# A change to a kernel

A Trainium2 kernel in raw Bass. Each change is traced through the code before it is run; then its result is given, and at the end why.

## The inputs

From the reference program:

~~~python
kernel_name = 'mk_decoder_preln_d2_seqx_r4_1b1cef'
~~~

The reference program's inputs, by name, type and shape:

~~~text
x: float32 [4, 512, 512]
ctx_1024: float32 [4, 512, 256]
L0_attn_Wq: float32 [512, 256]
L0_attn_Wk: float32 [512, 256]
L0_attn_Wkg1: float32 [512, 16]
L0_attn_Wkg2: float32 [16, 256]
L0_attn_bkg2: float32 [256]
L0_attn_Wv: float32 [512, 512]
L0_attn_Wg: float32 [512, 512]
L0_attn_bg: float32 [512]
L0_attn_Wo: float32 [512, 512]
L0_attn_ln1_w: float32 [512]
L0_attn_ln2_w: float32 [512]
L0_attn_W1: float32 [512, 1408]
L0_attn_W3: float32 [512, 1408]
L0_attn_W2: float32 [1408, 512]
L0_xattn_Wq: float32 [128, 256]
L0_xattn_bq: float32 [128]
L0_xattn_Wk: float32 [128, 256]
L0_xattn_bk: float32 [128]
L0_ffn_Wr: float32 [32, 512]
L0_ffn_U: float32 [32, 512, 16]
L0_ffn_V: float32 [32, 16, 512]
L0_ffn_attr: float32 [32, 32]
L0_ffn_Wa: float32 [1, 32]
L1_attn_Wq: float32 [512, 2048]
L1_attn_Wk: float32 [512, 2048]
L1_attn_Wv: float32 [512, 2048]
L1_attn_conv_q_w: float32 [2048, 4]
L1_attn_conv_k_w: float32 [2048, 4]
L1_attn_conv_v_w: float32 [2048, 4]
L1_attn_A_log: float32 [1, 1, 16, 1]
L1_attn_Wfa: float32 [512, 128]
L1_attn_Wfb: float32 [128, 2048]
L1_attn_dt_bias: float32 [2048]
L1_attn_Wb: float32 [512, 16]
L1_attn_Wga: float32 [512, 128]
L1_attn_Wgb: float32 [128, 2048]
L1_attn_o_norm_w: float32 [128]
L1_attn_Wo: float32 [2048, 512]
L1_xattn_Wq: float32 [512, 512]
L1_xattn_bq: float32 [512]
L1_xattn_Wk: float32 [256, 512]
L1_xattn_bk: float32 [512]
L1_xattn_Wv: float32 [256, 512]
L1_xattn_bv: float32 [512]
L1_xattn_Wkv_dca: float32 [256, 1024]
L1_xattn_bkv_dca: float32 [1024]
L1_xattn_qn_w: float32 [32]
L1_xattn_qn_b: float32 [32]
L1_xattn_kn_w: float32 [32]
L1_xattn_kn_b: float32 [32]
L1_xattn_kn_dca_w: float32 [32]
L1_xattn_kn_dca_b: float32 [32]
L1_xattn_Wo: float32 [512, 512]
L1_xattn_bo: float32 [512]
L1_ffn_gate_w: float32 [512, 8]
L1_ffn_w1: float32 [8, 512, 448]
L1_ffn_w2: float32 [8, 448, 512]
L1_ffn_w3: float32 [8, 512, 448]
L1_ffn_sw1: float32 [512, 448]
L1_ffn_sw2: float32 [448, 512]
L1_ffn_sw3: float32 [512, 448]
L1_ffn_expert_bias: float32 [8]
~~~

## The kernel

This version passes the check below. Parts that the changes do not touch are left out, as marked.

~~~python
import math
from contextlib import ExitStack
import concourse.bass as bass
from concourse import mybir
ALU = mybir.AluOpType
ACT = mybir.ActivationFunctionType
AX_X = mybir.AxisListType.X
F32 = mybir.dt.float32
U32 = mybir.dt.uint32
P = 128
B, L, D = 4, 512, 512
TJ = L // P
KD = D // P
NT = B * TJ
LEVELS = [1, 2, 4, 8, 16, 32, 64]
class Signals:
    def __init__(self, nc, ctx, names, keys=None):
        self.nc = nc
        self.sems = [ctx.enter_context(nc.semaphore(n)) for n in names]
        self.of = dict(zip(keys or names, self.sems))
    def __getitem__(self, name):
        return self.of[name]
    def clear(self):
        nums = sorted(s.num for s in self.sems)
        run = [nums[0], nums[0]]
        for n in nums[1:] + [None]:
            if n == run[1] + 1:
                run[1] = n
                continue
            self.nc.sync.sem_clear(range(run[0], run[1] + 1))
            run = [n, n]
    def fresh(self):
        self.clear()
        self.nc.all_engine_barrier()
# ... lines 35 to 42 left out
def layernorm_T(nc, C, S, b, xT, w=None):
    x, xn, ps = C.x, C.xn, C.ps
# ... lines 45 to 77 left out
    ps = C.ps
# ... lines 79 to 118 left out
def rows(ap):
    return ap.rearrange("(k p) n -> p k n", p=P)
def everywhere(ap, p=P):
    return ap.rearrange("(a n) -> a n", a=1).broadcast_to((p, ap.shape[0]))
# ... lines 123 to 129 stand in the diff
    with nc.Block() as blk:
        @blk.sync
        def _(sp):
            clear_part(sp, C, part)
def gla_layer(nc, C, W):
    H, KH, VH, F = 16, 16, 32, 1408
    FM = F // P
    x, ps, ident = C.x, C.ps, C.ident
    with ExitStack() as ctx:
        def sb(name, shape, dt=F32):
            return ctx.enter_context(nc.sbuf_tensor("g_" + name, shape, dt))
        S = Signals(nc, ctx, ["g_ld"])
# ... lines 142 to 148 left out
        C.xn = xa
        C.xr = sb("xr", [P, TJ, D])
# ... lines 151 to 154 left out
        def sa(name, shape, dt=F32):
            return ctx2.enter_context(nc.sbuf_tensor("ga_" + name, shape, dt))
        o_all = sb("o_all", [P, NT, D])
        with ctx2:
# ... lines 159 to 211 left out
            with nc.Fori(0, B) as b:
# ... lines 213 to 215 left out
                with nc.Block() as blk:
                    @blk.tensor
                    def _(pe):
# ... lines 219 to 222 left out
                        for j in range(TJ):
                            for n, w in ((2 * (j % 2), wv), (2 * (j % 2) + 1, wg)):
                                if j >= 2:
                                    pe.wait_ge(Sc["c_v" if w is wv else "c_vb"], j - 1)
# ... lines 227 to 231 left out
                    def _(act):
                        act.wait_ge(Sc["c_gp"], 1)
                        act.copy(lr[:, :], ps[0:KH, 7, :])
                        for j in range(TJ):
                            act.wait_ge(Sc["c_p"], 2 * j + 1)
                            act.copy(v[:, j, :], ps[:, 2 * (j % 2), :]).then_inc(Sc["c_v"], 1)
# ... lines 238 to 246 left out
                for t0 in range(0, KD, 2):
# ... lines 248 to 250 left out
                    with nc.Block() as blk:
# ... lines 252 to 326 left out
                        def _(act):
# ... lines 328 to 336 left out
                            for u in range(2):
                                s = St_[u]
                                act.wait_ge(s["qk"], 1)
                                act.copy(qS[:, u, :], ps[:, 4 * u + 1, :]).then_inc(s["qk_sb"], 1)
                                act.wait_ge(s["qk"], 2)
                                act.mul(kS[:, u, :], ps[:, 4 * u + 2, :], float(VH) ** -0.5).then_inc(s["qk_sb"], 1)
# ... lines 343 to 361 left out
                            for c in range(TJ):
                                for u in range(2):
                                    act.wait_ge(St_[u]["o"], c + 1)
                                    act.copy(o[:, c, hs(u)], ps[:, 4 * u + 1 + c % 2, 0:P]).then_inc(St_[u]["o_sb"], 1)
# ... lines 366 to 442 left out
                with nc.Block() as blk:
# ... lines 444 to 469 left out
                    def _(act):
# ... lines 471 to 475 left out
                        for k in range(KD):
                            act.wait_ge(Sn["n_tr"], k + 1)
                            act.copy(xT[:, k, :], ps[:, k, :]).then_inc(Sn["n_trc"], 1)
# ... lines 479 to 491 left out
        w1 = sb("w1", [P, KD, F])
        w3 = sb("w3", [P, KD, F])
        w2 = sb("w2", [P, FM, D])
        sl = sb("sl", [P, 2, L])
        hT = sb("hT", [P, FM, L])
# ... lines 497 to 501 left out
        with nc.Block() as blk:
            @blk.sync
            def _(sp):
                for g, (a, z) in enumerate(GROUPS):
                    own = slice(P * a, P * z)
                    sp.dma_start(w1[:, :, own], rows(W["L0_attn_W1"])[:, :, own]).then_inc(Sf[f"f_w{g}"], 16)
                    sp.dma_start(w3[:, :, own], rows(W["L0_attn_W3"])[:, :, own]).then_inc(Sf[f"f_w{g}"], 16)
                sp.dma_start(w2[:, :, :], rows(W["L0_attn_W2"])).then_inc(Sf["f_w2nd"], 16)
                clear_part(sp, C, 1)
            @blk.tensor
            def _(pe):
# ... lines 513 to 521 left out
                for b in range(B):
# ... lines 523 to 538 left out
                    pe.wait_ge(Sf["f_g"], FM * b + FM)
# ... lines 540 to 603 left out
def context_mix(nc, C, W):
    CK = 2
    x, ps, ident = C.x, C.ps, C.ident
# ... lines 607 to 612 left out
    with ExitStack() as ctx:
        def sb(name, shape, dt=F32):
            return ctx.enter_context(nc.sbuf_tensor("m_" + name, shape, dt))
        S = Signals(nc, ctx, ["ln_var", "ln_rstd", "ln_xn", "m_w", "m_ctx0", "m_ctx1", "m_made", "m_got", "m_e", "m_max",
                              "m_exp", "m_p", "m_yy", "m_x"])
# ... lines 618 to 631 left out
        with nc.Block() as blk:
            @blk.sync
            def _(sp):
                sp.dma_start(wq[:, :, :], rows(W["L0_xattn_Wq"])).then_inc(S["m_w"], 16)
                sp.dma_start(wk[:, :, :], rows(W["L0_xattn_Wk"])).then_inc(S["m_w"], 16)
# ... lines 637 to 773 left out
def low_rank_ffn(nc, C, W):
    NS, R, AD = 32, 16, 32
    x, ps, ident = C.x, C.ps, C.ident
# ... lines 777 to 782 left out
    with ExitStack() as ctx:
        def sb(name, shape, dt=F32):
            return ctx.enter_context(nc.sbuf_tensor("f_" + name, shape, dt))
        S = Signals(nc, ctx, ["ln_var", "ln_rstd", "ln_xn", "f_wr", "f_wu", "f_wv", "f_at", "f_aw", "f_awg", "f_made",
                              "f_got", "f_max", "f_exp", "f_hu", "f_hg", "f_y", "f_x"])
# ... lines 788 to 795 left out
        iota = sb("iota", [P, NS])
        sc = sb("sc", [P, TJ, NS])
        top = sb("top", [P, TJ, 8])
# ... lines 799 to 809 left out
        with nc.Block() as blk:
            @blk.sync
            def _(sp):
                sp.dma_start(wr[:, :, :], rows(W["L0_ffn_Wr"])).then_inc(S["f_wr"], 16)
                sp.dma_start(U[:, :, :], rows(W["L0_ffn_U"])).then_inc(S["f_wu"], 16)
                sp.dma_start(V[:, :, :], rows(W["L0_ffn_V"])).then_inc(S["f_wv"], 16)
# ... lines 816 to 872 left out
            def _(act):
                def take(i):
# ... lines 875 to 881 left out
                    else:
                        if b >= 1:
                            act.wait_ge(S["f_hg"], TJ * b)
                        op = act.copy(sc[:, :, :], bank[:, 0:TJ * NS].rearrange("p (j s) -> p j s", s=NS))
# ... lines 886 to 889 left out
                        act.activation(e[:, j, :], sc[:, j, :], ACT.Exp, bias=nmx[:, j:j + 1], accum_out=sm[:, j:j + 1])
                    act.drain().then_inc(S["f_exp"], 1)
# ... lines 892 to 898 stand in the diff
                    take(i)
                exps(0)
# ... lines 901 to 909 left out
            def _(dve):
# ... lines 911 to 941 left out
                def gated(b):
                    for j in range(TJ):
                        dve.wait_ge(S["f_hu"], TJ * b + j + 1)
                        if b >= 1 and j == 0:
                            dve.wait_ge(S["f_made"], AT[("H", b - 1, KD - 1)] + 1)
                        dve.tensor_tensor(hg[:, j, :].rearrange("p (s r) -> p s r", r=R),
                                          ps[:, j, :].rearrange("p (s r) -> p s r", r=R),
                                          e[:, j, :].unsqueeze(2).broadcast_to((P, NS, R)), ALU.mult
                                          ).then_inc(S["f_hg"], 1)
                ln_stats(dve, C, S, 0)
                norm(0)
                dve.wait_ge(S["f_at"], 48)
# ... lines 954 to 974 left out
def delta_attention(nc, C, W):
    LAST = len(LEVELS) - 1
    H, NCH = 16, NT
    TOK = B * L
    x, ps, ident = C.x, C.ps, C.ident
    with ExitStack() as ctx:
        def sb(name, shape, dt=F32):
            return ctx.enter_context(nc.sbuf_tensor("d_" + name, shape, dt))
        S = Signals(nc, ctx, ["d_ld", "d_scr", "d_w", "d_xT", "d_tr", "d_fgb", "d_got", "d_beta", "d_exp", "ln_var", "ln_rstd",
                              "ln_xn"])
# ... lines 985 to 993 left out
        with ExitStack() as pre:
# ... lines 995 to 999 left out
            with nc.Block() as blk:
                @blk.sync
                def _(sp):
                    sp.dma_start(wfa[:, :, :], rows(W["L1_attn_Wfa"])).then_inc(S["d_w"], 16)
                    sp.dma_start(wga[:, :, :], rows(W["L1_attn_Wga"])).then_inc(S["d_w"], 16)
                    sp.dma_start(wb[:, :, :], rows(W["L1_attn_Wb"])).then_inc(S["d_w"], 16)
# ... lines 1006 to 1008 left out
                    for n, name in enumerate(("q", "k", "v")):
                        sp.dma_start(cw[:, n], rows(W[f"L1_attn_conv_{name}_w"])).then_inc(S["d_ld"], 16)
# ... lines 1011 to 1048 left out
                def _(act):
                    def turned(b):
                        for k in range(KD):
                            act.wait_ge(S["d_tr"], KD * b + k + 1)
                            act.copy(xT[:, k, L * b:L * b + L], ps[:, 4 + k, :]).then_inc(S["d_xT"], 1)
                    turned(0)
                    for b in range(B):
                        own = slice(L * b, L * b + L)
                        act.wait_ge(S["d_fgb"], 4 * b + 1)
                        act.copy(f1T[:, own], ps[:, 0, :]).then_inc(S["d_got"], 1)
# ... lines 1059 to 1061 left out
                        act.copy(g1T[:, own], ps[:, 1, :]).then_inc(S["d_got"], 1)
# ... lines 1063 to 1087 left out
        NS, NCU, TU, SUB = 2, TJ * 2, 2 * L, 8
# ... lines 1089 to 1119 left out
        def second(ap, w):
# ... lines 1121 to 1133 left out
        def emit(h0, nmain, nprep, k0):
# ... lines 1135 to 1145 left out
            with nc.Block() as blk:
                @blk.sync
                def _(sp):
                    def beta(u):
                        if u >= 1:
                            sp.wait_ge(S["p_kq0"], NS * u)
                        sp.dma_start(bdec[:, :], C.scratch[bass.ds(head(u), 1), TU * par(u):TU * par(u) + TU]
                                     .broadcast_to((P, TU))).then_inc(S["p_beta"], 16)
# ... lines 1154 to 1178 left out
                def _(pe):
# ... lines 1180 to 1325 left out
                    def recur(u, c):
# ... lines 1327 to 1333 left out
                        for s in range(NS):
                            if c >= 1:
                                pe.wait_ge(S["r_w"], 6 * u + NS * (c - 1) + s + 1)
                            else:
                                pe.wait_ge(S["l_ktc"], NS * u + s + 1)
                                pe.wait_ge(S["l_new"], 14 * u + NS * LAST + s + 1)
# ... lines 1340 to 1406 left out
                def _(act):
# ... lines 1408 to 1455 left out
                    def level(u, l, w):
# ... lines 1457 to 1475 left out
                        if l == LAST:
                            for s in range(NS):
                                act.wait_ge(S["l_kt"], NS * u + s + 1)
                                act.copy(of(M_, s), ps[:, s, :]).then_inc(S["l_ktc"], 1)
                    def recur(u, c):
                        for s in range(NS):
# ... lines 1482 to 1485 left out
                            act.copy(U_[:, s, :], ps[:, s, P:2 * P]).then_inc(S["r_uc"], 1)
                        for s in range(NS):
                            act.wait_ge(S["r_o"], NCU * u + NS * c + s + 1)
                            act.copy(Y_[:, TJ * s + c, :], ps[:, 2 + s, 0:P]).then_inc(S["r_oc"], 1)
# ... lines 1490 to 1758 left out
        S = Signals(nc, ctx, ["p_wo", "p_wt", "p_beta", "p_gate", "p_abs", "p_max", "p_sp", "p_sum", "p_dec", "p_pad",
                              "p_conv", "p_silu", "p_ksq", "p_qsq", "p_go", "p_th", "p_qs", "p_qc", "p_ks", "p_ln", "p_nk",
                              "p_kn", "p_kq0", "p_kq", "p_dg", "p_dgm", "p_vt", "p_vv", "p_sg",
                              "l_pairs", "l_masked", "l_scaled", "l_y", "l_yc", "l_upd", "l_new", "l_tr", "l_trc", "l_kt",
                              "l_ktc", "r_ks", "r_w", "r_u", "r_uc", "r_o", "r_oc", "r_st", "r_new", "r_ms", "r_var",
                              "r_rs", "r_ot", "r_og", "r_y", "r_yx", "m_m", "m_y"])
# ... lines 1765 to 1786 left out
def cross_attention(nc, C, W):
    H, HD, CK, NM, G4 = 16, 32, 2, L - 16, 4
    NG = NT * G4
    x, ps, ident = C.x, C.ps, C.ident
# ... lines 1791 to 1811 left out
    FIRST = [("K", 0), ("K", 1), ("K", 2), ("K", 3), ("Q", 0)]
# ... lines 1813 to 1815 left out
    with ExitStack() as ctx:
        def sb(name, shape, dt=F32):
            return ctx.enter_context(nc.sbuf_tensor("a_" + name, shape, dt))
        S = Signals(nc, ctx, ["ln_var", "ln_rstd", "ln_xn", "x_w0", "x_w1", "x_w2", "x_w3", "x_ctx0", "x_ctx1", "x_cen",
                              "x_zero", "x_nw",
                              "w_made", "w_act", "w_dve", "x_sq", "x_red", "x_nrm", "x_s", "x_max", "x_nmd",
                              "x_ed", "x_exp", "x_ede", "x_ratio", "x_pr", "x_pt", "x_pta", "x_ptd", "x_mix", "x_ot",
                              "x_bo"])
# ... lines 1824 to 1866 left out
        with nc.Block() as blk:
            @blk.sync
            def _(sp):
# ... lines 1870 to 1878 left out
                sp.dma_start(wkv[:, :, 0:D], rows(W["L1_xattn_Wk"])).then_inc(S["x_w0"], 16)
                sp.dma_start(wkv[:, :, D:2 * D], rows(W["L1_xattn_Wv"])).then_inc(S["x_w0"], 16)
                context(0)
                sp.dma_start(wdc[:, :, :], rows(W["L1_xattn_Wkv_dca"])).then_inc(S["x_w1"], 16)
                context(1)
                sp.dma_start(wo[:, :, :], rows(W["L1_xattn_Wo"])).then_inc(S["x_w3"], 16)
                sp.dma_start(bo[:, :], everywhere(W["L1_xattn_bo"])).then_inc(S["x_w3"], 16)
# ... lines 1886 to 2004 left out
            def _(act):
# ... lines 2006 to 2039 left out
                def turned(G, u):
                    if 0 <= G < NG:
# ... lines 2042 to 2044 left out
                        act.copy(pT[:, G % 2, u, :], ps[:, 4 + u % 2, :]).then_inc(S["x_pta"], 1)
                act.dma_start(isd[:, :], W["c_isd"]).then_inc(S["x_w2"], 16)
                act.dma_start(bkv[:, 0:D], everywhere(W["L1_xattn_bk"])).then_inc(S["x_w2"], 16)
                act.dma_start(bkv[:, D:2 * D], everywhere(W["L1_xattn_bv"])).then_inc(S["x_w2"], 16)
                act.dma_start(bq[:, :], everywhere(W["L1_xattn_bq"])).then_inc(S["x_w2"], 16)
                act.dma_start(bdc[:, 0:2 * D], everywhere(W["L1_xattn_bkv_dca"])).then_inc(S["x_w2"], 16)
                act.dma_start(wq[:, :, :], rows(W["L1_xattn_Wq"])).then_inc(S["x_w1"], 16)
# ... lines 2052 to 2077 left out
            def _(dve):
# ... lines 2079 to 2102 left out
                def squares(i):
# ... lines 2104 to 2107 left out
                    dve.tensor_reduce(mom[:, m % 2, :], heads(sq[:, m % 2, :]), AX_X, ALU.add).then_inc(S["x_red"], 1)
# ... lines 2109 to 2118 left out
                def maxima(G):
# ... lines 2120 to 2129 left out
                    dve.tensor_reduce(nmd[:, s, :], sd[:, s, :, :], AX_X, ALU.max, negate=True).then_inc(S["x_nmd"], 1)
# ... lines 2131 to 2260 left out
                    if t % TJ == 2 and g == 0 and t // TJ + 1 < B:
                        ln_rstd(pool, C, S, t // TJ + 1)
# ... lines 2263 to 2272 stand in the diff
    MADE = {i: n + 1 for n, i in enumerate(MISC)}
    BANK = {i: 6 + n % 2 for n, i in enumerate(MISC)}
    SORTED = MISC.index(("R", 0))
    SLOTS = 8
    x, ps, ident = C.x, C.ps, C.ident
    with ExitStack() as ctx:
        def sb(name, shape, dt=F32):
# ... lines 2280 to 2295 stand in the diff
        top = sb("top", [P, TJ, 8])
        idx = sb("idx", [P, TJ, 8], U32)
        idxf = sb("idxf", [P, NT, 2])
        oh = sb("oh", [P, NT, 2, E])
        prod = sb("prod", [P, TJ, 2, E])
        csx = sb("csx", [P, NT + 1, E])
        sel = sb("sel", [P, NT, E])
        pos = sb("pos", [P, NT, E])
        s2 = sb("s2", [P, NT, 2])
        posf = sb("posf", [P, NT, 2])
        posu = sb("posu", [P, 2, NT], U32)
        nmx = sb("nmx", [P, NT])
# ... lines 2308 to 2322 stand in the diff
        PAIRS = [(j, r) for q in range(0, NT, 2) for r in range(2) for j in (q, q + 1)]
        def xn_of(j):
            return xn[:, j, :]
        def evicted(item):
# ... lines 2327 to 2333 stand in the diff
            @blk.sync
            def _(sp):
                sp.dma_start(gw[:, :, :], rows(W["L1_ffn_gate_w"])).then_inc(S["e_ld"], 16)
# ... lines 2337 to 2389 stand in the diff
            def _(pe):
                def ready(item):
# ... lines 2392 to 2415 left out
                def rank(b):
# ... lines 2417 to 2420 left out
                    pe.matmul(bank[:, 0:TJ * E], C.ones[:, :],
                              csx[:, TJ * b:TJ * b + TJ, :].rearrange("p j e -> p (j e)"), start=False, stop=True
                              ).then_inc(S["m_made"], 1)
                def count():
                    bank = ready("C")
                    pe.matmul(bank[:, 0:E], C.ones[:, :], csx[:, NT, :], start=True, stop=True).then_inc(S["m_made"], 1)
                def turn(i):
                    slot = i % 2
# ... lines 2429 to 2451 stand in the diff
                            if c >= 2:
                                pe.wait_ge(Se["ex_g" if q else "ex_sl"], c - 1)
                            for k in range(KD):
                                rhs = xT[:, k, TS * s:TS * s + TS] if i is None else xs[:, i % 2, k, :]
                                mm = pe.matmul(ps[0:FP, 2 * (c % 2) + q, 0:TS], wt[:, k, FP * m:FP * m + FP], rhs,
                                               start=(k == 0), stop=(k == KD - 1))
# ... lines 2458 to 2489 stand in the diff
                    down(n - 1)
                down(LAST)
            @blk.scalar
            def _(act):
                def normed(b):
                    for k in range(KD):
                        act.wait_ge(S["m_made"], MADE[("T", b, k)])
                        act.copy(xT[:, k, L * b:L * b + L], ps[:, BANK[("T", b, k)], :]).then_inc(S["m_act"], 1)
                def scores(b):
                    act.wait_ge(S["m_made"], MADE[("G", b)])
                    act.copy(sc[:, TJ * b:TJ * b + TJ, :],
                             ps[:, BANK[("G", b)], 0:TJ * E].rearrange("p (j s) -> p j s", s=E)).then_inc(S["m_act"], 1)
                def exps(b):
                    act.wait_ge(S["e_max"], b + 1)
                    for j in range(TJ * b, TJ * b + TJ):
# ... lines 2505 to 2525 stand in the diff
                        if c >= 2:
                            act.wait_ge(Se["ex_g"], c - 1)
                        act.activation(sl[:, c % 2, :], ps[0:FP, 2 * (c % 2), 0:TS], ACT.Silu).then_inc(Se["ex_sl"], 1)
                normed(0)
                scores(0)
                normed(1)
# ... lines 2532 to 2552 stand in the diff
            def _(dve):
                def choose(b):
                    cs = slice(TJ * b, TJ * b + TJ)
                    dve.wait_ge(S["m_act"], evicted(("G", b))[1])
                    dve.tensor_reduce(nmx[:, cs], sc[:, cs, :], AX_X, ALU.max, negate=True)
# ... lines 2558 to 2584 left out
                    dve.tensor_reduce(s2[:, cs, :], prod[:, :, :, :], AX_X, ALU.add)
                    dve.drain().then_inc(S["e_sel"], 1)
                def ranked(b):
                    dve.wait_ge(S["m_made"], MADE[("R", b)])
                    dve.tensor_copy(pos[:, TJ * b:TJ * b + TJ, :],
                                    ps[:, BANK[("R", b)], 0:TJ * E].rearrange("p (j s) -> p j s", s=E)
                                    ).then_inc(S["m_dve"], 1)
                def tiles_of():
# ... lines 2593 to 2602 stand in the diff
                        dve.drain()
                    dve.scalar_tensor_tensor(pos[:, :, :], tb[:, :].unsqueeze(1).broadcast_to((P, NT, E)), float(TS),
                                             pos[:, :, :], ALU.mult, ALU.add)
                    dve.tensor_tensor(cmp[:, :, :], tb[:, :].unsqueeze(1).broadcast_to((P, NR, E)),
                                      iota[:, 0:NR].unsqueeze(2).broadcast_to((P, NR, E)), ALU.is_le)
# ... lines 2608 to 2619 left out
                def scored(q):
                    for j, r in PAIRS[4 * q:4 * q + 4]:
                        if r == 0:
                            if j >= 4:
                                dve.wait_ge(S[f"e_sct{j % 4}"], 16 * (j // 4))
                            op = dve.tensor_scalar(rows_[:, j % 4, :], xn[:, j, :], s2[:, j, 0:1], None, ALU.mult)
                        else:
                            if j % 2 == 0:
                                dve.drain()
                            op = dve.tensor_scalar(xn[:, j, :], xn[:, j, :], s2[:, j, 1:2], None, ALU.mult)
                        op.then_inc(S["e_row"], 1)
                def gated(n, m):
                    c = FM * n + m
# ... lines 2633 to 2657 stand in the diff
                        dve.wait_ge(Se[f"ex_ga{q % NT}"], 16 * (q // NT + 1))
                        if r:
                            dve.drain()
                        op = dve.tensor_tensor(x[:, t, :], x[:, t, :], xn[:, q % NT, :], ALU.add)
                    op.then_inc(Se["ex_add"], 1)
# ... lines 2663 to 2668 left out
                ln_stats(dve, C, S, 1)
                ln_norm(dve, C, S, 0, xn_of)
# ... lines 2671 to 2680 stand in the diff
                choose(1)
# ... lines 2682 to 2699 stand in the diff
                        for t in range(NT - 4):
                            gathered(t)
                added(LAST)
# ... lines 2703 to 2706 left out
            def _(pool):
# ... lines 2708 to 2711 left out
                for n, (j, r) in enumerate(PAIRS):
                    pool.wait_ge(S["e_row"], n + 1)
                    pool.indirect_dma_start(
# ... lines 2715 to 2722 stand in the diff
                        if q >= NT:
                            pool.wait_ge(Se["ex_add"], (q - NT) // 2 + 1)
                        pool.indirect_dma_start(
                            xn[:, q % NT, :], None, C.rows_out,
                            bass.IndirectOffsetOnAxis(ap=posu[:, r, t:t + 1], axis=0)).then_inc(Se[f"ex_ga{q % NT}"], 16)
def program(nc, W, out, scratch, stages):
    with ExitStack() as ctx:
        C = Chip()
        sb = lambda name, shape: ctx.enter_context(nc.sbuf_tensor(name, shape, F32))
        C.x = sb("x", [P, NT, D])
        C.ident = sb("ident", [P, P])
        C.ones = sb("ones", [P, P])
        C.st = sb("st", [P, TJ, 6])
        C.mv = sb("mv", [P, TJ, 2])
        C.var = sb("var", [P, TJ])
        C.ss = sb("ss", [P, TJ])
        C.rstd = sb("rstd", [P, TJ])
        C.eps5 = sb("eps5", [P, 1])
        C.eps6 = sb("eps6", [P, 1])
        C.lnsd = sb("lnsd", [P, 1])
        C.ps = ctx.enter_context(nc.psum_tensor("ps", [P, 8, 512], F32))
        C.mva = ctx.enter_context(nc.sbuf_tensor("mva", [P, NT, 2], F32))
        C.rstda = sb("rstda", [P, NT])
        C.zero = sb("zero", [P, D // 2])
# ... lines 2747 to 2754 stand in the diff
        with nc.Block() as blk:
            @blk.sync
            def _(sp):
                for b in range(B):
                    sp.dma_start(C.x[:, TJ * b:TJ * b + TJ, :], xv[:, TJ * b:TJ * b + TJ, :]).then_inc(S["x_in"], 16)
                sp.dma_start(C.ident[:, :], W["c_ident"]).then_inc(S["x_in"], 16)
# ... lines 2761 to 2771 left out
def shape_constants():
    import numpy as np
    mask = np.zeros((P, len(LEVELS), P // 2), np.float32)
    second = np.zeros((P, len(LEVELS)), np.float32)
    for l, w in enumerate(LEVELS):
        second[:, l] = np.arange(P) // w % 2
        t = np.arange(P).reshape(-1, 2, w)[:, 1, :].reshape(-1)
        mask[:, l, :] = (np.arange(P)[:, None] // (2 * w) == t[None, :] // (2 * w)) & (second[:, l:l + 1] == 0)
# ... lines 2780 to 2786 stand in the diff
    import concourse.bacc as bacc
    from concourse.bass_utils import run_bass_kernel_spmd as run
    nc = bacc.Bacc("TRN2", target_bir_lowering=False, num_devices=1)
    arrays = {n: np.ascontiguousarray(layout(n, np.asarray(a))) for n, a in inputs.items()}
    arrays.update(shape_constants())
    W = {n: nc.dram_tensor("in_" + n, a.shape, mybir.dt.from_np(a.dtype), kind="ExternalInput").ap()
         for n, a in arrays.items()}
    out = nc.dram_tensor("out_0", (B, L, D), F32, kind="ExternalOutput").ap()
# ... lines 2795 to 2818 left out
~~~

## The check

Each version is built for the chip and then run in the instruction-level simulator with its race detector on. The run must end, and the outputs must be finite and agree with the reference within bounds. A version can fail by a data race, a semaphore race, a deadlock, NaN or inf, wrong values, a read of memory that it has not written, or a refusal by the build. The simulator fills memory that was never written with NaN and refuses most reads of bytes that still belong to an earlier tile.

## Change 1, to the kernel above

~~~diff
--- before.py
+++ after.py
@@ -123,7 +123,7 @@
 TILE_SIGNALS = ["gp", "qk", "qk_sb", "abs", "softplus", "summed", "decay", "products", "diag", "diag_sb",
                 "q_scaled", "k_scaled", "spread", "pairs", "masked", "kt", "kt_sb", "dstate", "state", "o", "o_sb"]
 def clear_part(sp, C, part):
-    n = 2048 if part < 2 else 23 * 256 - 4096
+    n = 2048 if part < 2 else 39 * P - 4096
     into = C.rows_in[2048 * part:2048 * part + n].rearrange("(p n) (h e) -> p (n h) e", p=P, h=2)
     sp.dma_start(into, C.zero[:, :].unsqueeze(1).broadcast_to((P, n // 64, D // 2))).then_inc(C.cleared, 16)
 def clear_rows(nc, C, part):
@@ -892,7 +892,7 @@
                 act.dma_start(attr[:, :, :].rearrange("p s a -> p (s a)"),
                               everywhere(W["L0_ffn_attr"].rearrange("s a -> (s a)"))).then_inc(S["f_at"], 16)
                 act.dma_start(wa[:, :], everywhere(W["L0_ffn_Wa"].rearrange("o a -> (o a)"))).then_inc(S["f_at"], 16)
-                act.dma_start(iota[:, :], everywhere(W["c_iota"])).then_inc(S["f_at"], 16)
+                act.dma_start(iota[:, :], everywhere(W["c_iota"][0:NS])).then_inc(S["f_at"], 16)
                 act.wait_ge(S["f_aw"], 1)
                 act.activation(aw[:, :], aw[:, :], ACT.Sigmoid).then_inc(S["f_awg"], 1)
                 for i in norm_items(0):
@@ -2263,10 +2263,10 @@
 def expert_ffn(nc, C, W):
     E, F, TOK = 8, 448, B * L
     FM, FP = 4, 112
-    TS = 256
+    TS = P
     NR = 2 * TOK // TS + E - 1
     NS = TOK // TS
-    FIRST = 5
+    FIRST, EARLY, WS, WD = 10, 4, 3, 2
     TILES = [(s, None) for s in range(FIRST)] + [(None, i) for i in range(NR)] + [(s, None) for s in range(FIRST, NS)]
     LAST = len(TILES) - 1
     MISC = [i for b in range(B) for i in [("T", b, k) for k in range(KD)] + [("G", b)]] + [("R", b) for b in range(B)] + ["C"]
@@ -2280,16 +2280,16 @@
             return ctx.enter_context(nc.sbuf_tensor("e_" + name, shape, dt))
         S = Signals(nc, ctx, ["ln_var", "ln_rstd", "ln_xn", "e_ld", "e_sw", "m_made", "m_act", "m_dve", "e_max", "e_exp",
                               "e_sel", "e_pos", "e_row", "e_te", "e_sct0", "e_sct1", "e_sct2", "e_sct3", "e_sctx"])
-        Se = Signals(nc, ctx, ["ex_tr", "ex_xt", "ex_h", "ex_sl", "ex_g", "ex_y", "ex_yx", "ex_w13_0", "ex_w13_1",
-                               "ex_w2_0", "ex_w2_1", "ex_xr_0", "ex_xr_1", "ex_yst_0", "ex_yst_1", "ex_out", "ex_add"]
+        Se = Signals(nc, ctx, ["ex_tr", "ex_xt", "ex_h", "ex_sl", "ex_g", "ex_y", "ex_yx", "ex_xr_0", "ex_xr_1", "ex_out", "ex_add"]
+                     + [f"ex_{a}_{n}" for a, c in (("w13", WS), ("w2", WD)) for n in range(c)] + [f"ex_yst_{n}" for n in range(4)]
                      + [f"ex_ga{n}" for n in range(NT)])
         xn = sb("xn", [P, NT, D])
         xT = sb("xT", [P, KD, TOK])
         gw = sb("gw", [P, KD, E])
         eb = sb("eb", [P, E])
-        iota = sb("iota", [P, 32])
+        iota = sb("iota", [P, 64])
         tri = sb("tri", [P, P])
-        thr = sb("thr", [P, E])
+        thr = sb("thr", [P, TOK // TS])
         sc = sb("sc", [P, NT, E])
         e = sb("e", [P, NT, E])
         bi = sb("bi", [P, NT, E])
@@ -2308,15 +2308,16 @@
         sm = sb("sm", [P, NT])
         cnt = sb("cnt", [P, E])
         cmp = sb("cmp", [P, NR, E])
+        over = sb("over", [P, E, TOK // TS])
         nt = sb("nt", [P, E])
         tb = sb("tb", [P, E])
         te = sb("te", [P, NR])
         teu = sb("teu", [P, NR], U32)
-        w1 = [sb(f"w1_{n}", [P, KD, F]) for n in range(3)]
-        w3 = [sb(f"w3_{n}", [P, KD, F]) for n in range(3)]
-        w2 = [sb(f"w2_{n}", [FP, FM, D]) for n in range(3)]
+        w1 = [sb(f"w1_{n}", [P, KD, F]) for n in range(WS + 1)]
+        w3 = [sb(f"w3_{n}", [P, KD, F]) for n in range(WS + 1)]
+        w2 = [sb(f"w2_{n}", [FP, FM, D]) for n in range(WD + 1)]
         rows_ = sb("rows", [P, 4, D])
-        xr = sb("xr", [P, 2, 2, D])
+        xr = sb("xr", [P, 2, D])
         xs = sb("xs", [P, 2, KD, TS])
         sl = sb("sl", [FP, 2, TS])
         hT = sb("hT", [FP, 2, FM, TS])
@@ -2327,7 +2328,7 @@
             mine = [m for m in MISC[:MISC.index(item) + 1] if (m[0] in "TG") == (item[0] in "TG")]
             return ("m_act" if item[0] in "TG" else "m_dve"), len(mine)
         def row_tile(t, i):
-            return t[TS * i:TS * i + TS].rearrange("(j p) d -> p j d", p=P)
+            return t[TS * i:TS * i + TS]
         Se.clear()
         S.fresh()
         with nc.Block() as blk:
@@ -2337,53 +2338,54 @@
                 sp.dma_start(eb[:, :], everywhere(W["L1_ffn_expert_bias"])).then_inc(S["e_ld"], 16)
                 sp.dma_start(iota[:, :], everywhere(W["c_iota"])).then_inc(S["e_ld"], 16)
                 sp.dma_start(tri[:, :], W["c_tri"]).then_inc(S["e_ld"], 16)
-                sp.dma_start(w1[2][:, :, :], rows(W["L1_ffn_sw1"])).then_inc(S["e_sw"], 16)
-                sp.dma_start(w3[2][:, :, :], rows(W["L1_ffn_sw3"])).then_inc(S["e_sw"], 16)
-                sp.dma_start(w2[2][:, :, :], W["L1_ffn_sw2"].rearrange("(m p) n -> p m n", p=FP)).then_inc(S["e_sw"], 16)
+                sp.dma_start(w1[WS][:, :, :], rows(W["L1_ffn_sw1"])).then_inc(S["e_sw"], 16)
+                sp.dma_start(w3[WS][:, :, :], rows(W["L1_ffn_sw3"])).then_inc(S["e_sw"], 16)
+                sp.dma_start(w2[WD][:, :, :], W["L1_ffn_sw2"].rearrange("(m p) n -> p m n", p=FP)).then_inc(S["e_sw"], 16)
                 def up_weights(i, ex):
-                    slot = i % 2
+                    slot = i % WS
                     sp.dma_start(w1[slot][:, :, :], W["L1_ffn_w1"][bass.ds(ex, 1)].rearrange("a (k p) n -> p (a k) n", p=P)
                                  ).then_inc(Se[f"ex_w13_{slot}"], 16)
                 def down_weights(i, ex):
-                    slot = i % 2
+                    slot = i % WD
                     sp.dma_start(w2[slot][:, :, :], W["L1_ffn_w2"][bass.ds(ex, 1)].rearrange("a (m p) n -> p (a m) n", p=FP)
                                  ).then_inc(Se[f"ex_w2_{slot}"], 16)
                 def rows_of(i):
-                    sp.dma_start(xr[:, i % 2, :, :], row_tile(C.rows_in, i)).then_inc(Se[f"ex_xr_{i % 2}"], 16)
+                    sp.dma_start(xr[:, i % 2, :], row_tile(C.rows_in, i)).then_inc(Se[f"ex_xr_{i % 2}"], 16)
                 def results_of(i):
-                    slot = i % 2
-                    sp.wait_ge(Se["ex_yx"], 2 * (FIRST + i + 1))
-                    sp.dma_start(row_tile(C.rows_out, i), rows_[:, 2 * slot:2 * slot + 2, :]
-                                 ).then_inc(Se[f"ex_yst_{slot}"], 16)
+                    sp.wait_ge(Se["ex_yx"], FIRST + i + 1)
+                    sp.dma_start(row_tile(C.rows_out, i), rows_[:, i % 4, :]).then_inc(Se[f"ex_yst_{i % 4}"], 16)
                 sp.wait_ge(S["e_te"], 1)
-                ex = [sp.value_load(teu[0:1, i:i + 1], min_val=0, max_val=E - 1) for i in range(2)]
-                up_weights(0, ex[0])
-                down_weights(0, ex[0])
-                up_weights(1, ex[1])
+                ex = [sp.value_load(teu[0:1, i:i + 1], min_val=0, max_val=E - 1) for i in range(WS)]
+                for i in range(WS):
+                    up_weights(i, ex[i])
+                    if i < WD:
+                        down_weights(i, ex[i])
                 for r in range(4):
                     sp.wait_ge(S[f"e_sct{r}"], 16 * NT // 4)
                 sp.wait_ge(S["e_sctx"], 16 * NT)
                 rows_of(0)
                 rows_of(1)
                 for i in range(2, NR):
-                    ex.append(sp.value_load(teu[0:1, i:i + 1], min_val=0, max_val=E - 1))
-                    sp.wait_ge(Se["ex_h"], 2 * FM * (FIRST + i - 1))
-                    sp.wait_ge(Se["ex_tr"], 2 * (i - 1))
+                    sp.wait_ge(Se["ex_tr"], i - 1)
                     rows_of(i)
-                    up_weights(i, ex[i])
-                    if i >= 3:
-                        sp.wait_ge(Se["ex_y"], 2 * (FIRST + i - 2))
-                    down_weights(i - 1, ex[i - 1])
-                    if i >= 3:
-                        results_of(i - 3)
-                sp.wait_ge(Se["ex_y"], 2 * (FIRST + NR - 2))
-                down_weights(NR - 1, ex[NR - 1])
-                for i in range(NR - 3, NR):
+                    if i >= WS:
+                        ex.append(sp.value_load(teu[0:1, i:i + 1], min_val=0, max_val=E - 1))
+                        sp.wait_ge(Se["ex_h"], 2 * FM * (FIRST + i - WS + 1))
+                        up_weights(i, ex[i])
+                        if i >= 4:
+                            sp.wait_ge(Se["ex_y"], FIRST + i - 3)
+                            down_weights(i - 2, ex[i - 2])
+                    if i >= 4:
+                        results_of(i - 4)
+                for i in range(NR - 2, NR):
+                    sp.wait_ge(Se["ex_y"], FIRST + i - 1)
+                    down_weights(i, ex[i])
+                for i in range(NR - 4, NR):
                     results_of(i)
                 for t in range(NT):
                     sp.wait_ge(Se["ex_add"], t + 1)
-                    if t >= 2 * FIRST:
-                        sp.wait_ge(Se["ex_yx"], 2 * NR + t + 1)
+                    if t >= FIRST:
+                        sp.wait_ge(Se["ex_yx"], NR + t + 1)
                     sp.dma_start(C.out[:, t, :], x[:, t, :]).then_inc(Se["ex_out"], 16)
                 sp.wait_ge(Se["ex_out"], 16 * NT)
             @blk.tensor
@@ -2429,23 +2431,19 @@
                     if i == 0:
                         pe.wait_ge(S["m_dve"], evicted("C")[1])
                     pe.wait_ge(Se[f"ex_xr_{slot}"], 16 * (i // 2 + 1))
-                    for h in range(2):
-                        if i >= 1:
-                            pe.wait_ge(Se["ex_xt"], 2 * (i - 1) + h + 1)
-                        for k in range(2):
-                            for j in range(2):
-                                a = TS * k + P * j
-                                mm = pe.transpose(ps[:, 6 + h, a:a + P], xr[:, slot, j, P * (2 * h + k):P * (2 * h + k) + P],
-                                                  ident[:, :])
-                        mm.then_inc(Se["ex_tr"], 1)
+                    if i >= 2:
+                        pe.wait_ge(Se["ex_xt"], i - 1)
+                    for k in range(KD):
+                        mm = pe.transpose(ps[:, 6 + slot, P * k:P * k + P], xr[:, slot, P * k:P * k + P], ident[:, :])
+                    mm.then_inc(Se["ex_tr"], 1)
                 def up(n):
                     s, i = TILES[n]
-                    w = 2 if i is None else i % 2
+                    w = WS if i is None else i % WS
                     if n == 0:
                         pe.wait_ge(S["e_sw"], 3 * 16)
                     if i is not None:
-                        pe.wait_ge(Se["ex_xt"], 2 * (i + 1))
-                        pe.wait_ge(Se[f"ex_w13_{w}"], 32 * (i // 2 + 1))
+                        pe.wait_ge(Se["ex_xt"], i + 1)
+                        pe.wait_ge(Se[f"ex_w13_{w}"], 32 * (i // WS + 1))
                     for m in range(FM):
                         c = FM * n + m
                         for q, wt in ((0, w1[w]), (1, w3[w])):
@@ -2458,32 +2456,35 @@
                             mm.then_inc(Se["ex_h"], 1)
                 def down(n):
                     s, i = TILES[n]
-                    w = 2 if i is None else i % 2
+                    w = WD if i is None else i % WD
                     pe.wait_ge(Se["ex_g"], FM * (n + 1))
                     if i is not None:
-                        pe.wait_ge(Se[f"ex_w2_{w}"], 16 * (i // 2 + 1))
-                    for j in range(2):
-                        if n >= 1:
-                            pe.wait_ge(Se["ex_yx"], 2 * (n - 1) + j + 1)
-                        for m in range(FM):
-                            mm = pe.matmul(ps[:, 4 + j, :], hT[:, n % 2, m, P * j:P * j + P], w2[w][:, m, :],
-                                           start=(m == 0), stop=(m == FM - 1))
-                        mm.then_inc(Se["ex_y"], 1)
+                        pe.wait_ge(Se[f"ex_w2_{w}"], 16 * (i // WD + 1))
+                    if n >= 2:
+                        pe.wait_ge(Se["ex_yx"], n - 1)
+                    for m in range(FM):
+                        mm = pe.matmul(ps[:, 4 + n % 2, :], hT[:, n % 2, m, :], w2[w][:, m, :],
+                                       start=(m == 0), stop=(m == FM - 1))
+                    mm.then_inc(Se["ex_y"], 1)
                 for b in (0, 1):
                     normed(b)
                     gate(b)
                 up(0)
+                up(1)
+                down(0)
                 for b in (2, 3):
                     normed(b)
                     gate(b)
                 rank(0)
                 rank(1)
-                up(1)
-                down(0)
+                up(2)
+                down(1)
+                up(3)
+                down(2)
                 rank(2)
                 rank(3)
                 count()
-                for n in range(2, LAST + 1):
+                for n in range(EARLY, LAST + 1):
                     up(n)
                     if n < LAST and TILES[n + 1][1] is not None:
                         turn(TILES[n + 1][1])
@@ -2505,21 +2506,20 @@
                         act.activation(e[:, j, :], sc[:, j, :], ACT.Exp, bias=nmx[:, j:j + 1], accum_out=sm[:, j:j + 1])
                     act.drain().then_inc(S["e_exp"], 1)
                 def gate_weights(i):
-                    slot = i % 2
+                    slot = i % WS
                     if i == 0:
                         act.wait_ge(S["e_te"], 1)
                     ex = act.value_load(teu[0:1, i:i + 1], min_val=0, max_val=E - 1)
-                    if i >= 2:
-                        act.wait_ge(Se["ex_h"], 2 * FM * (FIRST + i - 1))
+                    if i >= WS:
+                        act.wait_ge(Se["ex_h"], 2 * FM * (FIRST + i - WS + 1))
                     act.dma_start(w3[slot][:, :, :], W["L1_ffn_w3"][bass.ds(ex, 1)].rearrange("a (k p) n -> p (a k) n", p=P)
                                   ).then_inc(Se[f"ex_w13_{slot}"], 16)
                 def turned(i):
-                    for h in range(2):
-                        act.wait_ge(Se["ex_tr"], 2 * i + h + 1)
-                        if i >= 2 and h == 0:
-                            act.wait_ge(Se["ex_h"], 2 * FM * (FIRST + i - 1))
-                        act.copy(xs[:, i % 2, 2 * h:2 * h + 2, :].rearrange("p k t -> p (k t)"), ps[:, 6 + h, :]
-                                 ).then_inc(Se["ex_xt"], 1)
+                    act.wait_ge(Se["ex_tr"], i + 1)
+                    if i >= 2:
+                        act.wait_ge(Se["ex_h"], 2 * FM * (FIRST + i - 1))
+                    act.copy(xs[:, i % 2, :, :].rearrange("p k t -> p (k t)"), ps[:, 6 + i % 2, :]
+                             ).then_inc(Se["ex_xt"], 1)
                 def silus(n):
                     for c in range(FM * n, FM * n + FM):
                         act.wait_ge(Se["ex_h"], 2 * c + 1)
@@ -2532,21 +2532,23 @@
                 scores(1)
                 exps(0)
                 silus(0)
+                silus(1)
                 normed(2)
                 scores(2)
                 normed(3)
                 scores(3)
                 exps(1)
                 exps(2)
-                silus(1)
+                silus(2)
+                silus(3)
                 exps(3)
-                for n in range(2, LAST + 1):
+                for n in range(EARLY, LAST + 1):
                     silus(n)
-                    if n == 2:
-                        gate_weights(0)
-                        gate_weights(1)
-                    if TILES[n][1] is not None and TILES[n][1] + 2 < NR:
-                        gate_weights(TILES[n][1] + 2)
+                    if n == EARLY:
+                        for i in range(WS):
+                            gate_weights(i)
+                    if TILES[n][1] is not None and TILES[n][1] + WS < NR:
+                        gate_weights(TILES[n][1] + WS)
                     if n < LAST and TILES[n + 1][1] is not None:
                         turned(TILES[n + 1][1])
             @blk.vector
@@ -2593,10 +2595,10 @@
                     dve.wait_ge(S["m_made"], MADE["C"])
                     dve.tensor_copy(cnt[:, :], ps[:, BANK["C"], 0:E]).then_inc(S["m_dve"], 1)
                     dve.drain()
-                    dve.tensor_tensor(cmp[:, 0:E, :], cnt[:, :].unsqueeze(2).broadcast_to((P, E, E)),
-                                      thr[:, :].unsqueeze(1).broadcast_to((P, E, E)), ALU.is_gt)
-                    dve.drain()
-                    dve.tensor_reduce(nt[:, :], cmp[:, 0:E, :], AX_X, ALU.add)
+                    dve.tensor_tensor(over[:, :, :], cnt[:, :].unsqueeze(2).broadcast_to((P, E, TOK // TS)),
+                                      thr[:, :].unsqueeze(1).broadcast_to((P, E, TOK // TS)), ALU.is_gt)
+                    dve.drain()
+                    dve.tensor_reduce(nt[:, :], over[:, :, :], AX_X, ALU.add)
                     dve.drain()
                     for m in range(1, E):
                         dve.tensor_tensor(tb[:, m:m + 1], tb[:, m - 1:m], nt[:, m - 1:m], ALU.add)
@@ -2633,25 +2635,21 @@
                     dve.wait_ge(Se["ex_h"], 2 * c + 2)
                     dve.wait_ge(Se["ex_sl"], c + 1)
                     if m == 0 and n >= 2:
-                        dve.wait_ge(Se["ex_y"], 2 * (n - 1))
+                        dve.wait_ge(Se["ex_y"], n - 1)
                     dve.tensor_tensor(hT[:, n % 2, m, :], sl[:, c % 2, :], ps[0:FP, 2 * (c % 2) + 1, 0:TS],
                                       ALU.mult).then_inc(Se["ex_g"], 1)
                 def added(n):
                     s, i = TILES[n]
-                    for j in range(2):
-                        dve.wait_ge(Se["ex_y"], 2 * n + j + 1)
-                        if i is None:
-                            t = 2 * s + j
-                            dve.tensor_tensor(x[:, t, :], x[:, t, :], ps[:, 4 + j, :], ALU.add).then_inc(Se["ex_yx"], 1)
+                    dve.wait_ge(Se["ex_y"], n + 1)
+                    if i is None:
+                        op = dve.tensor_tensor(x[:, s, :], x[:, s, :], ps[:, 4 + n % 2, :], ALU.add)
+                    else:
+                        if i >= 4:
+                            dve.wait_ge(Se[f"ex_yst_{i % 4}"], 16 * (i // 4))
                         else:
-                            slot = i % 2
-                            if j == 0:
-                                if i >= 2:
-                                    dve.wait_ge(Se[f"ex_yst_{slot}"], 16 * (i // 2))
-                                else:
-                                    for r in (2 * slot, 2 * slot + 1):
-                                        dve.wait_ge(S[f"e_sct{r}"], 16 * NT // 4)
-                            dve.tensor_copy(rows_[:, 2 * slot + j, :], ps[:, 4 + j, :]).then_inc(Se["ex_yx"], 1)
+                            dve.wait_ge(S[f"e_sct{i}"], 16 * NT // 4)
+                        op = dve.tensor_copy(rows_[:, i % 4, :], ps[:, 4 + n % 2, :])
+                    op.then_inc(Se["ex_yx"], 1)
                 def gathered(t):
                     for r in range(2):
                         q = 2 * t + r
@@ -2671,10 +2669,11 @@
                 ln_norm(dve, C, S, 1, xn_of)
                 ln_stats(dve, C, S, 2)
                 dve.wait_ge(S["e_ld"], 4 * 16)
-                dve.tensor_scalar(thr[:, :], iota[:, 0:E], float(TS), None, ALU.mult)
+                dve.tensor_scalar(thr[:, :], iota[:, 0:TOK // TS], float(TS), None, ALU.mult)
                 choose(0)
-                for m in range(FM):
-                    gated(0, m)
+                for m in range(2 * FM):
+                    gated(m // FM, m % FM)
+                added(0)
                 ln_norm(dve, C, S, 2, xn_of)
                 ln_stats(dve, C, S, 3)
                 ln_norm(dve, C, S, 3, xn_of)
@@ -2682,18 +2681,19 @@
                 choose(2)
                 ranked(0)
                 ranked(1)
-                for m in range(FM):
-                    gated(1, m)
-                added(0)
+                for n in (2, 3):
+                    for m in range(FM):
+                        gated(n, m)
+                    added(n - 1)
                 choose(3)
                 ranked(2)
                 ranked(3)
                 tiles_of()
-                for n in range(2, LAST + 1):
+                for n in range(EARLY, LAST + 1):
                     for m in range(FM):
                         gated(n, m)
-                        if n in (2, 3):
-                            scored(FM * (n - 2) + m)
+                        if EARLY <= n < EARLY + 4 and m % 2:
+                            scored(2 * (n - EARLY) + m // 2)
                     added(n - 1)
                     if n == LAST:
                         dve.drain()
@@ -2715,8 +2715,8 @@
                         C.rows_in, bass.IndirectOffsetOnAxis(ap=posu[:, r, j:j + 1], axis=0),
                         xn[:, j, :] if r else rows_[:, j % 4, :], None
                         ).then_inc(S["e_sctx" if r else f"e_sct{j % 4}"], 16)
-                for slot in range(2):
-                    pool.wait_ge(Se[f"ex_yst_{slot}"], 16 * ((NR - slot + 1) // 2))
+                for slot in range(4):
+                    pool.wait_ge(Se[f"ex_yst_{slot}"], 16 * ((NR - slot + 3) // 4))
                 for t in range(NT):
                     for r in range(2):
                         q = 2 * t + r
@@ -2747,8 +2747,8 @@
         C.mhalf = sb("mhalf", [P, 16])
         C.cleared = ctx.enter_context(nc.semaphore("cleared"))
         C.scratch = scratch
-        C.rows_in = nc.dram_tensor("rows_in", (23 * 256, D), F32).ap()
-        C.rows_out = nc.dram_tensor("rows_out", (23 * 256, D), F32).ap()
+        C.rows_in = nc.dram_tensor("rows_in", (39 * P, D), F32).ap()
+        C.rows_out = nc.dram_tensor("rows_out", (39 * P, D), F32).ap()
         S = Signals(nc, ctx, ["x_in"])
         xv = W["x"].rearrange("b (j p) d -> p (b j) d", p=P)
         C.out = out.rearrange("b (j p) d -> p (b j) d", p=P)
@@ -2780,7 +2780,7 @@
     heads = np.kron(np.eye(4), np.ones((32, 32))).astype(np.float32)
     return {"c_heads": heads, "c_ident": np.eye(P, dtype=np.float32), "c_mask": mask, "c_masku": mask.astype(np.uint32),
             "c_tri": np.triu(np.ones((P, P), np.float32), 1),
-            "c_rowm": second, "c_rown": second - 1, "c_iota": np.arange(32, dtype=np.float32),
+            "c_rowm": second, "c_rown": second - 1, "c_iota": np.arange(64, dtype=np.float32),
             "c_isd": np.stack([np.arange(P) < P - 16, np.arange(P) >= P - 16], 1).astype(np.float32)}
 def kernel(**inputs):
     import numpy as np
~~~

### Trace

1. The hunks, in order.
- `clear_part`: the last part's `n` becomes `39 * P - 4096`.
- Low-rank FFN: `iota` reads `W["c_iota"][0:NS]`.
- Expert constants: `TS = P`, `FIRST, EARLY, WS, WD = 10, 4, 3, 2`.
- Semaphores: `ex_w13_*` x3, `ex_w2_*` x2, `ex_yst_*` x4. Buffers `iota`, `thr` change size.
- `over` is new; `w1`/`w3` have 4 copies, `w2` 3; `xr`, `xs`, `sl`, `hT` are halved. `row_tile` becomes 2-D.
- SP: weight, row and result loops, and output waits.
- PE: `turn` uses one bank of 6/7 per tile, `down` one bank of 4/5; the early order changes.
- ACT: `gate_weights`, `turned`, order. DVE: tile counts, `gated`, `added`, `scored`, order.
- Pool: waits on four `ex_yst`. DRAM tensors have 39*128 rows; `c_iota` has 64 entries.

2. Constants: NR = 4096/128 + 7 = 39, NS = 16, TILES = 10 + 39 + 6 = 55, LAST = 54. Rows are 4992. The last clear part has n = 896: 7 rows per partition, two halves each, so 14, and `n // 64` is 14. It covers rows 4096 to 4991 exactly.

3. Do 39 tiles suffice, and are the counts right? The sum of ceil(cnt/128) over 8 experts is at most 32 + 7 = 39. `over` compares cnt with 0, 128, ..., 1920; a count reaches at most 2048, giving 16. `thr` has 16 columns from `iota[:, 0:16]`, after `e_ld` reaches 64 (four loads). `iota[:, 0:NR]` needs 39 of 64. The low-rank destination is [P, 32], and its slice is 32 long. The `over` write is followed by `dve.drain()` before the reduce. These close.

4. Space, in bytes per partition. Program level: 32768 + 512 + 512 + 96 + 32 + 48 + 12 + 128 + 64 + 1024 + 64 = 35260.
Expert level: `xn` and `xT` 65536; `gw` to `bi` 128+32+256+512+64+1536 = 2528; `top` to `nmx` 384+1024+256+544+1024+384+64 = 3680; `sm` to `teu` 64+32+1248+512+32+32+156+156 = 2232; `w1`, `w3` 8 x 7168 = 57344; `w2` 3 x 8192 = 24576; `rows` 8192, `xr` 4096, `xs` 4096, `sl` 1024, `hT` 4096.
That sums to 177400, and the total is 212660. The Trainium skill's SBUF page gives about 208 KiB usable, 212992. The slack is 332 bytes. Rounding every tensor up to 32 bytes adds 132 + 8, giving 212800, which still fits. The old total was 210324. The sum fits narrowly; coarser padding or small hidden constants remain a risk.

5. Early order: can it deadlock? PE runs batches 0 and 1, `up(0)`, `up(1)`, `down(0)`, then batches 2 and 3. DVE runs `gated` for c = 0..7, `added(0)`, then norm 2. ACT runs `silus(0)`, `silus(1)`, then `normed(2)`. `up(1)` at c = 7 needs `ex_sl` and `ex_g` at 6, both available. `added(0)` needs `ex_y` >= 1 from `down(0)`, which precedes PE's batch 2.
Then PE runs `rank(0)`, `rank(1)`, `up(2)`, `down(1)`, `up(3)`, `down(2)`; DVE runs `choose(1)`, `choose(2)`, `ranked(0)`, `ranked(1)`, gated 2, added 1, gated 3, added 2; ACT runs exps 1 and 2, silus 2 and 3, exps 3. `added(1)` needs `down(1)`, after `up(2)`. `added(2)` needs `down(2)`, after `up(3)`, whose gating precedes it. `choose(3)` follows `added(2)`, and ACT reaches `exps(3)` after `silus(3)`. No cycle.

6. Is `x` changed before its normalisation reads it? `added(0..2)` touches x[0..2], batch 0; the norms still pending are batches 2 and 3. Later additions follow every norm. Tiles 0 to 3 read `xT` columns 0 to 511, batch 0, transposed by then.

7. PSUM. `up` uses banks 0 to 3 with unchanged waits. `down(n)` writes bank 4 + n%2 after `ex_yx` >= n-1, so `added(n-2)` has read it; DVE meanwhile reads the other bank. `hT[n%2]` is rewritten after `ex_y` >= n-1, which is `down(n-2)`. MISC has 25 items: "C" is index 24 in bank 6 and R3 is in bank 7. `turn(0)` waits for C's eviction, and DVE's in-order `m_dve` count includes R3, so `turn(1)` is covered too. `turn(i)` waits `ex_xt` >= i-1, so the copy of i-2 has finished. Four 128-column transposes fill one 512-column bank and `xs` is written as 512. No collision.

8. Routed inputs. `rows_of(i)` waits `ex_tr` >= i-1, meaning `turn(i-2)` left `xr[i%2]`. `turned(i)` waits `ex_h` >= 8*(9+i), i.e. `up(10+i-2)` complete, before rewriting `xs`. `up` waits `ex_xt` >= i+1.

9. Weights. Slot i%3 receives one DMA from SP and one from ACT, each after `ex_h` >= 8*(10+i-2), when tile i-3 was consumed. So `32 * (i // WS + 1)` cannot be met by a later round's increments. The shared `w1` and `w3` weights sit in index 3, outside the ring. For `w2`, i = 4 loads tile 2 after `ex_y` >= 11, when `down(10)`, routed tile 0, has read slot 0. The loop loads up to 36; the tail loads 37 and 38 after `ex_y` >= 46 and 47. `ex` holds three entries, then appends from i = 3, so indices match.

10. Can SP's `results_of(i-4)` block something it needs? At i = 20 it waits for `added(26)`, which needs `down(26)`, after `up(27)` and `turn(18)`. Weights 17, rows 18 and down weights 16 were issued at trips 17, 18 and 18. `added(26)` needs the result of tile 12, issued at trip 16. At the tail, `down(46)` needs `added(44)`, tile 34, needing result 30, already issued. It progresses.

11. `rows_[i%4]`: for i < 4, `added` waits `e_sct{i}` = 64, all four scatters of that slot; afterwards `ex_yst` = 16*(i//4). Each slot has one DMA in flight. Pool's totals are 10, 10, 10 and 9 stores for slots 0 to 3: (39-slot+3)//4 gives 10, 10, 10, 9. All `rows_out` rows are written before the gathers.

12. `scored`: n = 4..7 with odd m gives arguments 0 to 7, 32 pairs, all before tile 10 needs rows. ACT's `gate_weights(0..2)` come after `silus(4)`, and DVE runs `tiles_of()` before gating tile 4, so `e_te` arrives.

13. Output. Shared tile s >= 10 is n = 39 + s, and `ex_yx` >= 39 + t + 1 matches. Gathers for t < 12 follow `added(53)`, which covers s up to 14, and a drain. The rest follow `added(LAST)`; the lines between are left out.

14. Weighing: no count, slot or bank disagrees. The riskiest new access is the three-deep weight ring, closed by `ex_h` >= `2 * FM * (FIRST + i - WS + 1)`. The main remaining risk is the build's space limit with 332 bytes of slack. A pass is the forecast.

Verdict before the run: it passes the check (chance of passing: 85 in 100).

### Result

The version passed the check. It also gave the right result on a Trainium2 chip.

## Why change 1 passed

A near version was refused by the build:

~~~text
AssertionError: ran out of SBUF while allocating tensor e_xs (dt.float32[128, 2, 4, 128]); need 4096B, have 1056B (base=228288, top=229344)
  line 2795, in kernel: program(nc, W, out, scratch, STAGES)
  line 2770, in program: stage(nc, C, W)
  line 2321, in expert_ffn: xs = sb("xs", [P, 2, KD, TS])
  line 2280, in sb: return ctx.enter_context(nc.sbuf_tensor("e_" + name, shape, dt))
~~~

From that version to this one (the hunks that bear on the fault; 8 others are left out):

~~~diff
--- before.py
+++ after.py
@@ -2267,5 +2267,5 @@
     NR = 2 * TOK // TS + E - 1
     NS = TOK // TS
-    FIRST, EARLY, WS = 10, 4, 3
+    FIRST, EARLY, WS, WD = 10, 4, 3, 2
     TILES = [(s, None) for s in range(FIRST)] + [(None, i) for i in range(NR)] + [(s, None) for s in range(FIRST, NS)]
     LAST = len(TILES) - 1
@@ -2316,5 +2316,5 @@
         w1 = [sb(f"w1_{n}", [P, KD, F]) for n in range(WS + 1)]
         w3 = [sb(f"w3_{n}", [P, KD, F]) for n in range(WS + 1)]
-        w2 = [sb(f"w2_{n}", [FP, FM, D]) for n in range(WS + 1)]
+        w2 = [sb(f"w2_{n}", [FP, FM, D]) for n in range(WD + 1)]
         rows_ = sb("rows", [P, 4, D])
         xr = sb("xr", [P, 2, D])
~~~

The tightest place is SBUF space in the expert stage, and `w2 = [sb(f"w2_{n}", [FP, FM, D]) for n in range(WD + 1)]` with `WD = 2` keeps it inside. One `w2` buffer takes 4*512*4 = 8192 bytes per partition.

The near version has `range(WS + 1)`, four copies. Its message gives base 228288 and top 229344 when `xs` asks for 4096 bytes, so 1056 are left. One copy fewer puts the base at 220096 and leaves 9248. `xs`, `sl` and `hT` then need 4096 + 1024 + 4096 = 9216. They fit with 32 bytes over.

The deciding rule, that the allocation must end at or below top, comes from the message. The sizes come from the code. The SBUF page's 16 KiB descriptor reserve likely explains most of the gap between the tensor sum and the message's base. The top itself is 32 bytes below 224 KiB, so the page's approximate 208 KiB is not the exact limit.

The near version stopped at the build, so its synchronisation is not run.

The trace in hindsight. The forecast was right. Step 4 decided it, by adding up the space and finding a narrow fit. Its tensor sum of 212660 recounts correctly, but "The slack is 332 bytes", repeated in step 14 as "332 bytes of slack", is false: from the message the slack is 9248 - 9216 = 32. Rounding to 32 bytes gives 212800; if the reserve is exactly 16 KiB, the message implies another 128 bytes, whose owner is not printed, and a top 32 bytes lower. Step 4 did flag "small hidden constants" as a risk.

The result settles that doubt and the build's acceptance. The counts in steps 9 to 11 recount correctly. Step 13 leaves the lines between the gathers unexamined, as they are left out. The run on the chip gave the right result, which speaks for that run only.

To carry over. When a change deepens a weight ring in a nearly full SBUF, add every live tensor with its padding and the reserve, and treat a slack of a few hundred bytes as undecided, since unseen allocations and the allocator's exact top can take most of it.
